# A change to a kernel

A Trainium2 kernel in raw Bass. Each change is traced through the code before it is run; then its result is given, and at the end why.

## The inputs

The reference program's inputs, by name, type and shape:

~~~text
x: float32 [128, 32, 128]
cond_2048: float32 [128, 256]
L0_cond_W_in: float32 [512, 128]
L0_cond_W_conv: float32 [256, 1, 4]
L0_cond_b_conv: float32 [256]
L0_cond_ln_g: float32 [256]
L0_cond_ln_b: float32 [256]
L0_cond_W_xproj: float32 [48, 256]
L0_cond_W_dt: float32 [16, 16]
L0_cond_b_dt: float32 [16]
L0_cond_A_log: float32 [16]
L0_cond_D: float32 [256]
L0_cond_W_out: float32 [128, 256]
L0_ffn_Wqkv: float32 [6, 128, 3072]
L0_ffn_q_scale: float32 [6, 64]
L0_ffn_k_scale: float32 [6, 64]
L0_ffn_Wo: float32 [6, 1024, 128]
L0_ffn_ln_g: float32 [6, 128]
L0_ffn_ln_b: float32 [6, 128]
L0_ffn_W1: float32 [6, 128, 682]
L0_ffn_b1: float32 [6, 682]
L0_ffn_W2: float32 [6, 341, 128]
L0_ffn_b2: float32 [6, 128]
~~~

## The kernel

This version passes the check below. Parts that the changes do not touch are left out, as marked.

~~~python
from contextlib import ExitStack
import numpy as np
import concourse.bass as bass
from concourse import mybir
F32 = mybir.dt.float32
BF16 = mybir.dt.bfloat16
F32R = mybir.dt.float32r
ALU = mybir.AluOpType
ACT = mybir.ActivationFunctionType
AX = mybir.AxisListType
P = 128
B, S, DM = 128, 32, 128
# ... lines 13 to 16 left out
DEPTH, HEADS, DH = 6, 16, 64
INNER = HEADS * DH
# ... lines 19 to 21 left out
TILE_B = P // S
# ... lines 23 to 28 left out
HP = HEADS // 2
# ... lines 30 to 36 left out
def wait_for(eng, sem, count):
    if isinstance(count, int) and count <= 0:
        return
    eng.wait_ge(sem, count)
def cond_block(nc, d, res):
    with ExitStack() as ctx:
        def sb(name, shape, dt=F32):
            return ctx.enter_context(nc.sbuf_tensor(name, shape, dt))
# ... lines 45 to 114 left out
        with nc.Block() as block:
            @block.sync
            def _(sp):
# ... lines 118 to 131 left out
            def _(pool):
# ... lines 133 to 148 left out
            def _(pe):
# ... lines 150 to 193 left out
            def _(act):
                act.wait_ge(set_up, 1)
                act.copy(winT[:].rearrange("m r p -> m (r p)"), ptr[:]).then_inc(set_up_used, 1)
                act.wait_ge(set_up, 2)
                act.copy(woutT[:].rearrange("p f m -> p (f m)"), pconv[:, 0:2 * P]).then_inc(set_up_used, 1)
                act.copy(proj_w[:, :, 0:2 * DS],
# ... lines 200 to 202 left out
                act.copy(proj_w[:, :, 2 * DS:NPROJ], pgate[:, 0:2 * DS].rearrange("p (f n) -> p f n", f=2))\
                    .then_inc(set_up_used, 1)
                def xT_copy(t, k):
# ... lines 206 to 209 left out
                    act.copy(xT_ring[:, k, :], ptr[:, 0:P]).then_inc(xT_ready, 1)
# ... lines 211 to 248 left out
            def _(dve):
# ... lines 250 to 317 left out
        scan_phase(nc, ctx, sb, sem, pb, dict(ident=ident, xn=xn, gate=gate, nrm=nrm, neg_a=neg_a, proj_w=proj_w,
                                              woutT=woutT, bdt=bdt, dskip=dskip, ptr=ptr, pproj=pgate, pconv=pconv, res=res))
def scan_phase(nc, ctx, sb, sem, pb, a):
# ... lines 321 to 339 left out
    py = [pb(f"s_py{k}", [P, 512]) for k in range(2)]
# ... lines 341 to 356 left out
    live = lambda t: not isinstance(t, int) or 0 <= t < S
# ... lines 358 to 365 left out
    with nc.Block() as block:
        @block.sync
        def _(sp):
# ... lines 369 to 376 left out
        def _(pe):
# ... lines 378 to 424 left out
        def _(act):
# ... lines 426 to 437 left out
            def turn(t, k):
# ... lines 439 to 444 left out
                if live(t + 2):
                    act.wait_ge(xT_done, t + 3)
                    wait_for(act, proj_done, t + 2)
                    act.copy(xnT[:].rearrange("p f b -> p (f b)"), ptr[:, 0:2 * P]).then_inc(xT_copied, 1)
                if live(t - 2):
                    act.wait_ge(zT_done, t - 1)
                    act.copy(zT[:].rearrange("p f b -> p (f b)"), pzT[:, 0:2 * P]).then_inc(zT_copied, 1)
                    act.wait_ge(out_done, t - 1)
                    act.copy(res[:].rearrange("p (b t) -> p b t", t=S)[:, :, bass.ds(t - 2, 1)],
# ... lines 454 to 456 left out
        def _(pool):
# ... lines 458 to 481 left out
                                       cm[:, 1 - k, :].unsqueeze(2).to_broadcast([P, DS, P]), ALU.mult)\
                        .then_inc(cdiag_ready, 1)
            pool.memset(ones[:], 1.0).then_inc(ones_set, 1)
            pool.wait_ge(ones_set, 1)
            pool.wait_ge(zeroed, 1)
            turns(pool, turn)
        @block.vector
        def _(dve):
            def project(t, k):
                dve.wait_ge(proj_done, t + 1)
                wait_for(dve, u_ready, NPAIR * (t - 1))
                dve.tensor_scalar(bd[:, k, :], pproj[:, 0:DS], nrm[:, bass.ds(t, 1)], None, ALU.mult)\
                    .then_inc(proj_read, 1)
                wait_for(dve, cdiag_ready, t - 1)
                dve.tensor_copy(cm[:, k, :], pproj[:, DS:2 * DS]).then_inc(proj_read, 1)
                wait_for(dve, dt_tanh, t)
                dve.tensor_tensor(dtp[:], pproj[:, 2 * DS:NPROJ], bdt[:], ALU.add).then_inc(dt_pre, 1)
            def scan(t, k):
                dve.wait_ge(decay_ready, t + 1)
                wait_for(dve, h_ready, t)
                wait_for(dve, y_done, t - 1)
                for q, (lo, hi) in enumerate(PAIRS):
                    dve.wait_ge(u_ready, NPAIR * t + q + 1)
                    for s in range(lo, hi):
                        last = dve.scalar_tensor_tensor(h[:, k, s, :], h[:, 1 - k, s, :], decay[:, k, s:s + 1],
                                                        pu[q % 2][:, s - lo, :], ALU.mult, ALU.add)
                    last.then_inc(u_read, 1)
                dve.wait_ge(u_read, NPAIR * (t + 1))
                dve.wait_ge(side_ready, t + 1)
                flat = h[:, k, :, :].rearrange("p s c -> p (s c)")
                dve.tensor_scalar(flat, flat, 10.0, -10.0, ALU.min, ALU.max).then_inc(h_ready, 1)
            def gated(t, k):
                dve.wait_ge(y_done, t + 1)
                wait_for(dve, zT_done, t - 1)
                dve.tensor_tensor(z[:, k, :], py[k][:, 0:DI], at(gate, t), ALU.mult).then_inc(z_ready, 1)
            def turn(t, k):
                if live(t):
                    scan(t, k)
                if live(t + 2):
                    project(t + 2, k)
                if live(t - 1):
                    gated(t - 1, 1 - k)
            dve.memset(h[:, 1, :, :], 0.0).then_inc(zeroed, 1)
            dve.wait_ge(zeroed, 1)
            turns(dve, turn)
def stack(nc, d, res):
    with ExitStack() as ctx:
        def sb(name, shape, dt=F32):
            return ctx.enter_context(nc.sbuf_tensor(name, shape, dt))
        def pb(name, shape):
            return ctx.enter_context(nc.psum_tensor(name, shape, F32))
        def sem(name):
            return ctx.enter_context(nc.semaphore(name))
        ident = sb("ident_sb", [P, P])
        ident_b = sb("ident_b", [P, P], BF16)
        center = sb("center_sb", [P, P])
        mean = sb("mean_sb", [P, P])
        mask_f = sb("mask_f", [P, HEADS * S])
        mask_b = sb("mask_b", [P, HEADS * S], BF16)
        rot_const = sb("rot_const", [P, 4, DH])
        eps_c = sb("eps_c", [P, 1])
        norm_c = sb("norm_c", [P, 1])
        floor_c = sb("floor_c", [P, 2])
        w_raw = sb("w_raw", [DM, 3 * INNER])
        w_hi = sb("w_hi", [DM, 3 * INNER], F32R)
        w_lo = sb("w_lo", [DM, 3 * INNER], F32R)
        wo = sb("wo", [P, HP, DM])
        w1 = sb("w1", [DM, 2 * HID])
        w2 = sb("w2", [P, 3, DM])
        b1 = sb("b1", [P, 2, 3])
        ln_par = sb("ln_par", [DM, 3])
        qk_scale = sb("qk_scale", [P, 2, DH])
        rot = sb("rot", [P, 4, DH])
        xs_hi = sb("xs_hi", [DM, GTOK], F32R)
        xs_lo = sb("xs_lo", [DM, GTOK], F32R)
        sq = sb("sq", [P, INNER])
        ss = sb("ss", [P, 2, HEADS])
        over_floor = sb("over_floor", [P, 2, HEADS])
        ln_ss = sb("ln_ss", [P, 2, HEADS])
        inv = sb("inv", [P, 2, 2, HEADS])
# ... lines 562 to 568 stand in the diff
        pr = sb("pr", [P, HEADS * S])
        den = sb("den", [P, HEADS])
        rden = sb("rden", [P, HEADS])
        prT = sb("prT", [P, HEADS * S])
        pT = sb("pT", [P, TILE_B, HEADS, S])
        oT = sb("oT", [P, 2, HP, GT, P])
        fs = sb("fs", [DM, GTOK])
        fc = sb("fc", [DM, GTOK])
        fsq = sb("fsq", [DM, GTOK])
        frs = sb("frs", [DM, GTOK])
        fn = sb("fn", [DM, GTOK])
        gt = sb("gt", [P, 3, GTOK])
        pa = [pb(f"pa{k}", [P, INNER]) for k in range(2)]
        px = pb("px", [P, INNER])
        ps = pb("ps", [P, HEADS * S])
        pg = pb("pg", [P, GTOK])
# ... lines 585 to 591 stand in the diff
        s = {n: sem(n) for n in names}
        heads = lambda ap: ap.rearrange("p (h e) -> p h e", e=DH)
        halves = lambda ap: ap.rearrange("p (h f e) -> p h f e", f=2, e=DH // 2)
        keys = lambda ap: ap.rearrange("p (h j) -> p h j", j=S)
        over = lambda ap, n: ap.unsqueeze(2).to_broadcast([P, ap.shape[1], n])
        per_head = lambda ap: ap.unsqueeze(1).to_broadcast([P, HEADS, ap.shape[1]])
        def late(copy, dst, src):
            dst = dst.rearrange("p (b t) -> p b t", t=S)
            src = src.rearrange("p (b t) -> p b t", t=S)
            return copy(dst[:, :, 1:S], src[:, :, 0:S - 1])
        def group_steps(eng, body, new_layer):
            new_layer(0)
            body(0)
            body(1)
            with eng.Fori(2, GROUPS) as g:
                body(g)
            for l in range(1, DEPTH):
                new_layer(l)
                with eng.Fori(0, GROUPS) as g:
                    body(g + l * GROUPS)
            body(NG)
            body(NG + 1)
        def tile(i, j, back):
            n = i * GT + j - back
            return n, (j - back) % GT, not isinstance(i, int) or 0 <= n < NT
        def group(i, back):
            g = i - back
            return g, not isinstance(i, int) or 0 <= g < NG
        HALF_TOK = 2 * P
        with nc.Block() as block:
            @block.sync
            def _(sp):
                for dst, name in ((ident, "ident"), (center, "center"), (mean, "mean"), (mask_f, "mask")):
                    sp.dma_start(dst[:], d[name]).then_inc(s["const_loaded"], 16)
                sp.dma_start(rot_const[:].rearrange("p a e -> p (a e)"), d["rot"]).then_inc(s["const_loaded"], 16)
                def of(name, l):
                    ap = d[name][bass.ds(l, 1)]
                    return ap.rearrange("o a b -> (o a) b") if len(ap.shape) == 3 else ap
                def load_qkv(l):
                    sp.dma_start(w_raw[:], of("Wqkv", l)).then_inc(s["wqkv_loaded"], 16)
                def load_scales(l):
                    for c, name in enumerate(("q_scale", "k_scale")):
                        sp.dma_start(qk_scale[:, c, :], of(name, l).to_broadcast([P, DH]))\
                            .then_inc(s["qk_scale_loaded"], 16)
                def load_wo(l):
                    sp.dma_start(wo[:], of("Wo", l).rearrange("(h p) m -> p h m", p=P)).then_inc(s["wo_loaded"], 16)
                def load_ffn(l):
                    sp.dma_start(w1[:], of("W1", l)).then_inc(s["ffn_loaded"], 16)
                    w2_l, b1_l = of("W2", l), of("b1", l)
                    two = 2 * P
                    sp.dma_start(w2[:, 0:2, :], w2_l[0:two, :].rearrange("(h p) m -> p h m", p=P))\
                        .then_inc(s["ffn_loaded"], 16)
                    sp.dma_start(w2[0:HID - two, 2, :], w2_l[two:HID, :]).then_inc(s["ffn_loaded"], 16)
                    for c in range(2):
                        at = c * HID
                        sp.dma_start(b1[:, c, 0:2], b1_l[:, at:at + two].rearrange("o (h p) -> p (o h)", p=P))\
                            .then_inc(s["ffn_loaded"], 16)
                        sp.dma_start(b1[0:HID - two, c, 2:3], b1_l[:, at + two:at + HID].rearrange("o p -> p o"))\
                            .then_inc(s["ffn_loaded"], 16)
                    for c, name in enumerate(("ffn_ln_g", "ffn_ln_b", "b2")):
                        sp.dma_start(ln_par[:, c:c + 1], of(name, l).rearrange("o p -> p o"))\
                            .then_inc(s["ffn_loaded"], 16)
                load_qkv(0)
                load_scales(0)
                load_wo(0)
                load_ffn(0)
                def body(i):
                    for j in range(GT):
                        n, _, live = tile(i, j, 3)
                        if live:
                            sp.wait_ge(s["turned"], n + 1)
                            wait_for(sp, s["pv_done"], n)
                            for b in range(TILE_B):
# ... lines 665 to 670 stand in the diff
                    sp.wait_ge(s["rot_ready"], ROT_OPS * l)
                    load_scales(l)
                for i in range(NG + 1):
                    body(i)
                    l, g = divmod(i, GROUPS)
                    if 0 < l < DEPTH and g == 0:
                        sp.wait_ge(s["wo_done"], i)
                        load_wo(l)
                    if 0 < l < DEPTH and g == 1:
                        sp.wait_ge(s["res_ready"], l * GROUPS + GROUPS)
                        load_ffn(l)
                    if l + 1 < DEPTH and g == 1:
                        load_next(l + 1)
            @block.tensor
            def _(pe):
                def project(i, j, c, full):
                    u = 3 * j
                    if j == 0:
                        pe.wait_ge(s["w_lo_ready"], 3 * (i // GROUPS) + c + 1)
                    for half in range(2):
                        at = slice(c * INNER + half * 512, c * INNER + half * 512 + 512)
                        for k, (x, w) in enumerate(((xs_hi, w_hi), (xs_hi, w_lo), (xs_lo, w_hi))):
                            last = pe.matmul(pa[(u + c) % 2][:, half * 512:half * 512 + 512], x[:, j * P:(j + 1) * P],
                                             w[:, at], start=(k == 0), stop=(k == 2))
                    last.then_inc(s[full], 1)
                def project_q(i, j):
                    n, j, live = tile(i, j, 0)
                    if live:
                        if j % 2 == 0:
                            pe.wait_ge(s["xs_ready"], 4 * i + j + 2)
                        wait_for(pe, s["sin_k"], n)
                        wait_for(pe, s["cos_k"], n)
                        project(i, j, 0, "q_full")
                def project_k(i, j):
                    n, j, live = tile(i, j, 0)
                    if live:
                        wait_for(pe, s["v_out"], n)
                        project(i, j, 1, "k_full")
                def project_v(i, j):
                    n, j, live = tile(i, j, 0)
                    if live:
                        pe.wait_ge(s["sin_q"], n + 1)
                        pe.wait_ge(s["cos_q"], n + 1)
                        project(i, j, 2, "v_full")
                def transposes(j, c, done):
                    for hp in range(HP):
                        last = pe.transpose(px[:, hp * P:(hp + 1) * P], qk_r[:, j % 2, c, hp * P:(hp + 1) * P], ident[:])
                    last.then_inc(s[done], 1)
                def transpose_q(i, j):
                    n, j, live = tile(i, j, 1)
                    if live:
                        pe.wait_ge(s["rot_q"], n + 1)
                        wait_for(pe, s["pv_out"], n - 2)
                        transposes(j, 0, "tq_done")
                def transpose_k(i, j):
                    n, j, live = tile(i, j, 1)
                    if live:
                        pe.wait_ge(s["norm_k"], n + 1)
                        pe.wait_ge(s["tq_out"], n + 1)
                        transposes(j, 1, "tk_done")
                def scores(i, j):
                    n, j, live = tile(i, j, 2)
                    if live:
# ... lines 734 to 746 stand in the diff
                    if live:
# ... lines 748 to 754 stand in the diff
                            at = (h % 2) * DH
                            last = pe.matmul(px[at:at + DH, (h // 2) * P:(h // 2 + 1) * P],
                                             v[:, j, h * DH:(h + 1) * DH], pT[:, :, h, :], start=True, stop=True,
                                             skip_group_check=True)
                        last.then_inc(s["pv_done"], 1)
                def project_out(i, lo, hi):
                    g, live = group(i, 1)
                    if live:
                        if lo == 0:
                            pe.wait_ge(s["pv_out"], GT * (g + 1))
                            pe.wait_ge(s["wo_loaded"], (g // GROUPS + 1) * 16)
                            wait_for(pe, s["res_ready"], g + GROUPS)
                        for hp in range(lo, hi):
                            heads_out = oT[:, bass.ds(g % 2, 1), hp, :, :].rearrange("p o t n -> p (o t n)")
                            last = pe.matmul(pg[:], wo[:, hp, :], heads_out, start=(hp == 0), stop=(hp == HP - 1))
                        if hi == HP:
                            last.then_inc(s["wo_done"], 1)
                def subtract_mean(i):
                    g, live = group(i, 2)
                    if live:
                        pe.wait_ge(s["fs_ready"], 2 * (g + 1))
                        pe.wait_ge(s["res_attn"], g + 1)
                        pe.matmul(pg[:], center[:], fs[:], start=True, stop=True).then_inc(s["center_done"], 1)
                def variance(i):
                    g, live = group(i, 2)
                    if live:
                        pe.wait_ge(s["fsq_ready"], g + 1)
                        pe.matmul(pg[:], mean[:], fsq[:], start=True, stop=True).then_inc(s["var_done"], 1)
                def gate_block(i, k):
                    g, live = group(i, 2)
                    if live:
                        if k == 0:
                            pe.wait_ge(s["fn_ready"], g + 1)
                            pe.wait_ge(s["ffn_loaded"], (g // GROUPS + 1) * FFN_DMAS * 16)
                        else:
                            pe.wait_ge(s["gate_out"], 3 * g + k)
                        at, m = HBLK[k]
                        pe.matmul(pg[0:m, :], w1[:, HID + at:HID + at + m], fn[:], start=True, stop=True)\
                            .then_inc(s["gate_done"], 1)
                def a_block(i, k):
                    g, live = group(i, 2)
                    if live:
                        if k == 0:
                            pe.wait_ge(s["gate_out"], 3 * g + 3)
                        else:
                            pe.wait_ge(s["h_ready"], 3 * g + k)
                        at, m = HBLK[k]
                        pe.matmul(pg[0:m, :], w1[:, at:at + m], fn[:], start=True, stop=True).then_inc(s["a_done"], 1)
                def down(i):
                    g, live = group(i, 2)
                    if live:
                        pe.wait_ge(s["h_ready"], 3 * g + 3)
                        for k, (at, m) in enumerate(HBLK):
                            last = pe.matmul(pg[:], w2[0:m, k, :], gt[0:m, k, :], start=(k == 0), stop=(k == 2))
# ... lines 809 to 816 stand in the diff
                            a_block(i, 1)
                        transpose_q(i, j)
                        if j == 1:
                            gate_block(i, 1)
                        if j == 0:
                            subtract_mean(i)
                        if j == 2:
                            a_block(i, 2)
                        project_k(i, j)
                        if j == 3:
                            project_out(i, 0, HP // 2)
                        transpose_k(i, j)
                        if j == 3:
                            project_out(i, HP // 2, HP)
                        if j == 1:
                            gate_block(i, 2)
                        if j == 2:
                            down(i)
                        if j == 0:
                            variance(i)
                        project_v(i, j)
                        weigh_values(i, j)
                        if j == 1:
                            a_block(i, 0)
                pe.wait_ge(s["const_loaded"], 5 * 16)
                pe.wait_ge(s["mask_ready"], 2)
                pe.wait_ge(s["zeroed"], 10)
                group_steps(pe, body, lambda l: None)
            @block.scalar
            def _(act):
                def square_q(i, j):
                    n, j, live = tile(i, j, 0)
                    if live:
                        act.wait_ge(s["q_full"], n + 1)
                        wait_for(act, s["sum_k"], n)
                        act.activation(sq[:], pa[(3 * j) % 2][:], ACT.Square).then_inc(s["sq_q"], 1)
                def square_k(i, j):
                    n, j, live = tile(i, j, 0)
                    if live:
                        act.wait_ge(s["k_full"], n + 1)
                        act.wait_ge(s["sum_q"], n + 1)
                        act.activation(sq[:], pa[(3 * j + 1) % 2][:], ACT.Square).then_inc(s["sq_k"], 1)
                def copy_v(i, j):
                    n, j, live = tile(i, j, 0)
                    if live:
                        act.wait_ge(s["v_full"], n + 1)
                        wait_for(act, s["pv_done"], n - 3)
                        act.copy(v[:, j, :], pa[(3 * j + 2) % 2][:]).then_inc(s["v_out"], 1)
                def floor_norms(i, j):
                    n, j, live = tile(i, j, 0)
                    if live:
                        act.wait_ge(s["sum_q"], n + 1)
                        act.wait_ge(s["sum_k"], n + 1)
                        act.activation(over_floor[:], ss[:], ACT.Relu, scale=2.0 ** NORM_SHIFT, bias=floor_c[:, 0:1])\
                            .then_inc(s["floored"], 1)
                def log_norms(i, j):
                    n, j, live = tile(i, j, 0)
                    if live:
                        act.wait_ge(s["floored"], n + 1)
                        act.activation(ln_ss[:], over_floor[:], ACT.Ln, bias=floor_c[:, 1:2]).then_inc(s["ln_done"], 1)
                def inverse_norms(i, j):
                    n, j, live = tile(i, j, 0)
                    if live:
                        act.wait_ge(s["ln_done"], n + 1)
                        wait_for(act, s["scaled"], n - 1)
                        wait_for(act, s["norm_k"], n - 1)
                        act.activation(inv[:, j % 2, :, :], ln_ss[:], ACT.Exp, scale=-0.5, bias=norm_c[:])\
                            .then_inc(s["inv_ready"], 1)
                def copy_qT(i, j):
                    n, j, live = tile(i, j, 1)
                    if live:
                        act.wait_ge(s["tq_done"], n + 1)
                        wait_for(act, s["scores_done"], n)
                        act.copy(qT[:].rearrange("p h n -> p (h n)"), px[:]).then_inc(s["tq_out"], 1)
                def copy_kT(i, j):
# ... lines 892 to 901 stand in the diff
                        act.wait_ge(s["scaled"], n + 1)
                        wait_for(act, s["turned"], n)
                        act.activation(pr[:], sm[:], ACT.Exp, scale=QK_SCALE).then_inc(s["exp_done"], 1)
                def copy_oT(i, j):
                    n, k, live = tile(i, j, 3)
                    if live:
                        g = i + (j - 3) // GT
                        act.wait_ge(s["pv_done"], n + 1)
                        if k == 0:
                            wait_for(act, s["wo_done"], g - 1)
                        act.copy(oT[:, bass.ds(g % 2, 1), :, k, :].rearrange("p o h n -> p (o h) n"),
                                 px[:].rearrange("p (h n) -> p h n", n=P)).then_inc(s["pv_out"], 1)
                def gate_bias(i, k):
                    g, live = group(i, 2)
                    if live:
                        m = HBLK[k][1]
                        act.wait_ge(s["gate_done"], 3 * g + k + 1)
                        act.activation(gt[0:m, k, :], pg[0:m, :], ACT.Identity, bias=b1[0:m, 1, k:k + 1])\
                            .then_inc(s["gate_out"], 1)
                def gelu(i):
                    g, live = group(i, 2)
                    if live:
                        act.wait_ge(s["gate_out"], 3 * g + 3)
                        act.activation(gt[:], gt[:], ACT.Gelu).then_inc(s["gelu_done"], 1)
                        act.preload_act_table_set(EXP_LN)
                def shift_hi(i, back, half):
                    g, live = group(i, back)
                    if live:
                        at = bass.ds((g % GROUPS) * GTOK + half * HALF_TOK, HALF_TOK)
                        to = slice(half * HALF_TOK, (half + 1) * HALF_TOK)
                        act.wait_ge(s["res_ready"], g + 1)
                        wait_for(act, s["v_full"], g * GT - 2 * (1 - half))
                        act.copy(xs_hi[0:64, to], res[0:64, at]).then_inc(s["xs_hi_ready"], 1)
                        late(act.copy, xs_hi[64:P, to], res[64:P, at]).then_inc(s["xs_hi_ready"], 1)
                def shift_ffn(i):
                    g, live = group(i, 1)
                    if live:
                        at = g % GROUPS * GTOK
                        act.wait_ge(s["res_attn"], g + 1)
                        wait_for(act, s["center_done"], g)
                        act.copy(fs[0:64, :], res[0:64, bass.ds(at, GTOK)]).then_inc(s["fs_ready"], 1)
                        late(act.copy, fs[64:P, :], res[64:P, bass.ds(at, GTOK)]).then_inc(s["fs_ready"], 1)
                def centre(i):
                    g, live = group(i, 2)
                    if live:
                        act.wait_ge(s["center_done"], g + 1)
                        act.copy(fc[:], pg[:]).then_inc(s["fc_ready"], 1)
                        act.wait_ge(s["fc_ready"], g + 1)
                        act.activation(fsq[:], fc[:], ACT.Square).then_inc(s["fsq_ready"], 1)
                def log_variance(i):
                    g, live = group(i, 2)
                    if live:
                        act.wait_ge(s["var_done"], g + 1)
                        act.activation(frs[:], pg[:], ACT.Ln, bias=eps_c[:]).then_inc(s["fln_done"], 1)
                def inverse_deviation(i):
                    g, live = group(i, 2)
                    if live:
                        act.wait_ge(s["fln_done"], g + 1)
                        act.activation(pg[:], frs[:], ACT.Exp, scale=-0.5).then_inc(s["frs_ready"], 1)
                def scale_shift(i):
                    g, live = group(i, 2)
                    if live:
                        act.wait_ge(s["ffn_loaded"], (g // GROUPS + 1) * FFN_DMAS * 16)
                        act.wait_ge(s["fn_mul"], g + 1)
                        act.activation(fn[:], fn[:], ACT.Identity, scale=ln_par[:, 0:1], bias=ln_par[:, 1:2])\
                            .then_inc(s["fn_ready"], 1)
                def new_layer(l):
                    act.wait_ge(s["wqkv_loaded"], 16 * (l + 1))
                    wait_for(act, s["v_full"], l * TILES)
                    for c in range(3):
                        at = slice(c * INNER, (c + 1) * INNER)
                        act.copy(w_hi[:, at], w_raw[:, at]).then_inc(s["w_hi_ready"], 1)
                def body(i):
                    for j in range(GT):
                        if j == 1:
                            gate_bias(i, 0)
                        square_q(i, j)
                        copy_qT(i, j)
                        if j == 1:
                            gate_bias(i, 1)
# ... lines 982 to 1012 left out
            def _(dve):
# ... lines 1014 to 1026 left out
                def times_sin(i, j, c, sq_sem, rotated, sin):
                    n, j, live = tile(i, j, 0)
                    if live:
# ... lines 1030 to 1032 left out
                        dve.tensor_tensor(halves(qk_t[:, c, :]), halves(pa[(3 * j + c) % 2][:])[:, :, ::-1, :],
                                          table.unsqueeze(1).to_broadcast([P, HEADS, 2, DH // 2]), ALU.mult)\
                            .then_inc(s[sin], 1)
                def turn_probs(i, j):
                    n, j, live = tile(i, j, 3)
                    if live:
                        dve.wait_ge(s["probs_done"], n + 1)
                        wait_for(dve, s["pT_loaded"], 16 * TILE_B * n)
                        dve.transpose(prT[:], pr[:]).then_inc(s["turned"], 1)
                def maximum(i, j):
                    n, j, live = tile(i, j, 1)
                    if live:
                        dve.wait_ge(s["scores_done"], n + 1)
# ... lines 1046 to 1089 left out
                def new_layer(l):
                    for c in range(3):
                        at = slice(c * INNER, (c + 1) * INNER)
# ... lines 1093 to 1096 left out
                def body(i):
                    for j in range(GT):
# ... lines 1099 to 1105 left out
                        times_sin(i, j, 0, "sq_q", "rot_q", "sin_q")
                        times_cos(i, j, 0, "sq_q", "tq_done", "cos_q")
                        sum_squares(i, j, 1, "sq_k", "sum_k")
                        times_cos(i, j, 1, "sq_k", "tk_done", "cos_k")
                        if j == 3:
                            add_attention(i)
                        times_sin(i, j, 1, "sq_k", "rot_k", "sin_k")
# ... lines 1113 to 1131 left out
            def _(pool):
                def shift_lo(i, back, half):
                    g, live = group(i, back)
                    if live:
                        at = bass.ds((g % GROUPS) * GTOK + half * HALF_TOK, HALF_TOK)
                        to = slice(half * HALF_TOK, (half + 1) * HALF_TOK)
                        chunk = 2 * g + half
# ... lines 1139 to 1153 left out
                def norm_keys(i, j):
                    n, j, live = tile(i, j, 1)
                    if live:
                        pool.wait_ge(s["rot_k"], n + 1)
                        pool.wait_ge(s["inv_ready"], n + 1)
                        k_r = heads(qk_r[:, j % 2, 1, :])
                        pool.tensor_tensor(k_r, k_r, over(inv[:, j % 2, 1, :], DH), ALU.mult).then_inc(s["norm_k"], 1)
# ... lines 1161 to 1173 left out
                def new_layer(l):
                    pool.wait_ge(s["qk_scale_loaded"], 32 * (l + 1))
                    wait_for(pool, s["cos_k"], l * TILES)
                    wait_for(pool, s["sin_k"], l * TILES)
                    for c in range(2):
# ... lines 1179 to 1181 left out
                        for f in range(2):
                            to, frm = slice(f * DH // 2, (f + 1) * DH // 2), slice((1 - f) * DH // 2, (2 - f) * DH // 2)
                            pool.tensor_tensor(rot[:, 2 * c + 1, to], rot_const[:, 2 * c + 1, to], sc[:, frm], ALU.mult)\
                                .then_inc(s["rot_ready"], 1)
                def body(i):
                    for j in range(GT):
                        rotate(i, j, 0, "cos_q", "sin_q", "rot_q")
# ... lines 1189 to 1192 left out
                        rotate(i, j, 1, "cos_k", "sin_k", "rot_k")
# ... lines 1194 to 1196 left out
                pool.memset(kT[:], 0.0).then_inc(s["zeroed"], 1)
# ... lines 1198 to 1205 left out
def add_input(nc, d, res):
    with ExitStack() as ctx:
        def sb(name, shape):
            return ctx.enter_context(nc.sbuf_tensor(name, shape, F32))
# ... lines 1210 to 1219 left out
        with nc.Block() as block:
            @block.sync
            def _(sp):
# ... lines 1223 to 1230 left out
            def _(pe):
# ... lines 1232 to 1239 left out
            def _(dve):
# ... lines 1241 to 1260 left out
def _shape_constants():
# ... lines 1262 to 1266 left out
    half = np.arange(0, DH, 2, dtype=f)
    inv_freq = f(1) / np.power(f(10000), half / f(DH))
    t = np.arange(S, dtype=f)
    freqs = t[:, None] * inv_freq[None, :]
    scale = ((half + f(0.4 * DH)) / f(1.4 * DH))[None, :] ** ((t - f(S // 2)) / f(S // 2))[:, None]
# ... lines 1272 to 1291 left out
~~~

## The check

Each version is built for the chip and then run in the instruction-level simulator with its race detector on. The run must end, and the outputs must be finite and agree with the reference within bounds. A version can fail by a data race, a semaphore race, a deadlock, NaN or inf, wrong values, a read of memory that it has not written, or a refusal by the build. The simulator fills memory that was never written with NaN and refuses most reads of bytes that still belong to an earlier tile.

## Change 1, to the kernel above

~~~diff
--- before.py
+++ after.py
@@ -562,7 +562,8 @@
         qk_r = sb("qk_r", [P, 2, 2, INNER])
         qk_t = sb("qk_t", [P, 2, INNER])
         qT = sb("qT", [P, HP, P])
-        kT = sb("kT", [P, HP, TILE_B, 2, S])
+        k_both = sb("k_both", [P, HP, P])
+        kT = sb("kT", [P, 2, HP, TILE_B, S])
         v = sb("v", [P, GT, INNER])
         top = sb("top", [P, HEADS])
         sm = sb("sm", [P, HEADS * S])
@@ -585,7 +586,7 @@
         names = """const_loaded mask_ready zeroed wqkv_loaded wo_loaded ffn_loaded
             qk_scale_loaded rot_ready w_hi_ready w_lo_ready xs_hi_ready xs_ready q_full k_full v_full
             sq_q sq_k sum_q sum_k floored ln_done inv_ready
-            cos_q cos_k sin_q sin_k rot_q rot_k norm_k tq_done tq_out tk_done tk_out v_out
+            cos_q cos_k sin_q sin_k rot_q rot_k norm_k tq_done tq_out tk_done tk_out kT_loaded v_out
             scores_done top_done sub_done scaled exp_done den_done rden_done probs_done turned pT_loaded pv_done pv_out
             wo_done res_attn fs_ready center_done fc_ready fsq_ready var_done fln_done frs_ready fn_mul fn_ready
             gate_done gate_out gelu_done a_done h_ready w2_done res_ready""".split()
@@ -665,6 +666,14 @@
                                 rows = slice(b * S, (b + 1) * S)
                                 sp.dma_start(pT[rows, b, :, :].rearrange("p h i -> p (h i)"), prT[rows, :])\
                                     .then_inc(s["pT_loaded"], 16)
+                        n, _, live = tile(i, j, 1)
+                        if live:
+                            sp.wait_ge(s["tk_out"], n + 1)
+                            wait_for(sp, s["scores_done"], n)
+                            for half in range(2):
+                                rows = slice(half * DH, (half + 1) * DH)
+                                sp.dma_start(kT[rows, half].rearrange("p h b j -> p (h b j)"),
+                                             k_both[rows].rearrange("p h n -> p (h n)")).then_inc(s["kT_loaded"], 16)
                 def load_next(l):
                     sp.wait_ge(s["w_lo_ready"], 3 * l)
                     load_qkv(l)
@@ -734,13 +743,12 @@
                         wait_for(pe, s["sub_done"], n)
                         pe.matmul(ps[:], ident_b[:], mask_b[:], start=True, stop=False, skip_group_check=True)
                         pe.wait_ge(s["tq_out"], n + 1)
-                        pe.wait_ge(s["tk_out"], 2 * (n + 1))
+                        pe.wait_ge(s["kT_loaded"], 32 * (n + 1))
                         for hp in range(HP):
                             for b in range(TILE_B):
                                 rows = slice(b * S, (b + 1) * S)
                                 last = pe.matmul(ps[rows, hp * 2 * S:(hp + 1) * 2 * S], qT[:, hp, rows],
-                                                 kT[:, hp, b, :, :].rearrange("p h j -> p (h j)"), start=False,
-                                                 stop=True, skip_group_check=True)
+                                                 kT[:, :, hp, b, :], start=False, stop=True, skip_group_check=True)
                         last.then_inc(s["scores_done"], 1)
                 def weigh_values(i, j):
                     n, j, live = tile(i, j, 3)
@@ -748,7 +756,7 @@
                         pe.wait_ge(s["pT_loaded"], 16 * TILE_B * (n + 1))
                         pe.wait_ge(s["v_out"], n + 1)
                         if not isinstance(n, int) or n + 2 < NT:
-                            pe.wait_ge(s["tk_out"], 2 * (n + 3))
+                            pe.wait_ge(s["tk_out"], n + 3)
                         else:
                             pe.wait_ge(s["pv_out"], n)
                         for h in range(HEADS):
@@ -809,8 +817,8 @@
                         last.then_inc(s["w2_done"], 1)
                 def body(i):
                     for j in range(GT):
+                        project_q(i, j)
                         scores(i, j)
-                        project_q(i, j)
                         if j == 1:
                             gate_block(i, 0)
                         if j == 2:
@@ -892,10 +900,8 @@
                     n, j, live = tile(i, j, 1)
                     if live:
                         act.wait_ge(s["tk_done"], n + 1)
-                        for half in range(2):
-                            rows = slice(half * DH, (half + 1) * DH)
-                            act.copy(kT[rows, :, :, half, :].rearrange("p h b j -> p (h b) j"),
-                                     px[rows, :].rearrange("p (h j) -> p h j", j=S)).then_inc(s["tk_out"], 1)
+                        wait_for(act, s["kT_loaded"], 32 * n)
+                        act.copy(k_both[:].rearrange("p h n -> p (h n)"), px[:]).then_inc(s["tk_out"], 1)
                 def exponentials(i, j):
                     n, j, live = tile(i, j, 2)
                     if live:
~~~

### Trace

1. The diff, hunk by hunk.
- SBUF: adds `k_both` [P, HP, P] fp32 (4096 B per partition). `kT` becomes [P, 2, HP, TILE_B, S], still 8192 B.
- Names: adds semaphore `kT_loaded`.
- SP: adds two DMAs per tile, `k_both` to `kT`, behind `tk_out` and `scores_done`.
- `scores`: waits `kT_loaded` and reads a strided moving operand.
- `weigh_values`: `tk_out` now counts one per tile.
- PE body: `project_q` goes before `scores`.
- `copy_kT`: one ACT copy into `k_both`, behind `kT_loaded`.

2. Space. The printed tiles of `stack`, with HID near 341, come to about 178 KB. `res` over 4096 tokens adds 16384 B, and `k_both` brings the total to about 198.9 KB. The Trainium skill's SBUF page gives about 208 KiB (212992 B) usable, so some 14 KB remain, though anything allocated outside the printed code is unseen.

3. Shapes. `kT[rows, half]` is [64, 8, 4, 32], flattened to 1024 elements. `k_both[rows]` is [64, 8, 128], also 1024. Column `h*128 + b*32 + j` agrees on both sides. Both start at partition 0 or 64, with partitions in dim 0.

4. Matmul operand. `kT[:, :, hp, b, :]` is [128, 2, 32] with steps 1024 and 1, giving 64 columns for the output `ps[rows, hp*64:(hp+1)*64]`. A split free pattern against a flat output also stands in `weigh_values`, whose `pT[:, :, h, :]` is [128, 4, 32] for 128 columns. The first 32 columns see half 0 (rows 0..63 filled) and the next 32 see half 1 (rows 64..127 filled), as the block layout did before.

5. Are the other halves written? `pool.memset(kT[:], 0.0)` covers all 8192 B. Could it land after the first DMA? PE waits `zeroed` 10 before any step, and the first DMA follows `tk_done`, then `tk_out` 1. The chain Pool, PE, ACT, SP orders the memset first. The DMAs touch only [0:64, 0] and [64:128, 1], so the zeros survive.

6. `kT` reuse. For tile n, SP has `sp.wait_ge(s["tk_out"], n + 1)` and `wait_for(sp, s["scores_done"], n)`. Tile 0 skips the second; tile 1 waits until the scores of tile 0 are done. The reader waits 32, then 64, and at the last tile 32*NT. Two DMAs share the semaphore, but each wait is for the whole total, and tile n+1's pair cannot be issued until `scores_done` n+1, which needed 32*(n+1). No later increments can fill in for an unfinished DMA.

7. `k_both` reuse. ACT waits `kT_loaded` 32*n before writing tile n, so both DMA reads of tile n-1 have completed. The copy writes all 1024 columns on all partitions, so nothing unwritten is read.

8. `px` reuse. Formerly the `tk_out` wait in `scores` protected the first `transpose_q` calls. At step 2, `scores` of tile 0 waits `kT_loaded` 32, which implies `tk_out` 1, and still stands before `transpose_q` of tile 1. In `weigh_values` of tile n, `tk_out` n+3 means tile n+2 was copied out, with one increment per copy: tile 0 waits 3, a middle tile 40 waits 43, tile NT-3 waits NT. The last two wait `pv_out` n. The count is consistent.

9. `pa` under the moved `project_q`. At j=1 it writes `pa[1]`, last used by k of j=0 (`(0+1)%2`); at j=0 it writes `pa[0]`, used by k of j=3 (10 % 2). Its waits `sin_k` n and `cos_k` n cover the DVE reads, and ACT's square comes before them through `sq_k`. No order was borrowed from `scores`.

10. Does the move deadlock against DVE? At step t DVE runs `maximum` for tile t-1, whose scores are PE step t+1. `project_q` there now comes first and needs `sin_k` and `cos_k` of tile t. If `maximum` stood before `times_sin` k, the two would block each other. The printed run from `times_sin` q to `times_sin` k has no `maximum` in it. Placing it before `times_sin` q would already block the passing version, because `project_v` at step t waits `sin_q` t+1 before PE can reach step t+1. So `maximum` stands after `times_sin` k, and both signals come first.

11. Does SP's order close a cycle? SP step t first waits `turned` for tile t-3, then issues `kT` for tile t-1, which the scores at PE step t+1 need. Were `turn_probs(t-3)` after `maximum(t-1)` on DVE, this would hang. But `weigh_values` at PE step t already needs that turn, ahead of the scores at t+1, so the passing order has the turn first.

12. ACT at step t waits for tile t-2's DMAs, issued at SP step t-1 after `scores_done` t-2, that is PE step t-1. No forward edge appears.

13. SP's weight waits. After body i SP may wait `wo_done` i or `res_ready`. All `kT` loads through tile 4i+2 are already issued. The next, tile 4i+3, serves scores at PE step 4i+5, which is behind `weigh_values` at step 4i+4 that already needs the next SP body. That blocking point is no earlier than before.

14. `xs_ready` under the move. `project_q` at PE step 4g needs chunk 2g. ACT's body opens with `square_q`, so its shift belongs to an earlier step, where printed waits on scores reach only tile t-2. Pool's call of `shift_lo` is in left-out lines. Should it follow work on tile t-1's scores in the same step, a hang would result; the printed lines do not show that.

15. Tail. SP runs i up to NG, and at i=NG only j=0 is live for back 1, tile NT-1. Every tile gets its pair, and `scores` of NT-1 at body NG, j=1 finds 32*NT.

16. Weighing. The riskiest new access is the DMA write of `kT` beside the PE reads, closed by `wait_for(sp, s["scores_done"], n)` and the `kT_loaded` wait. The remaining doubt is the moved `project_q` against Pool's unseen order. No fault follows from the printed lines, so the forecast is a pass.

Verdict before the run: it passes the check (chance of passing: 80 in 100).

### Result

The version deadlocked.

~~~text
DeadlockException: Deadlock detected!
simulate(): machine quiescent with 18 timeline(s) still parked — deadlock:
  Core 0: DVE waits for PE, PE waits for DVE.
  The program has branches, so an instruction said to be still to come may never run.
  Core 0: DVE is stuck at I-10849 (TensorReduce, kernel.py:1052): scores_done (Sem193) is 30 and must be >= 31. PE I-5542 (Matmult, kernel.py:750) would add 1, but comes 41 instructions after I-5495, where PE is stuck; 21 more instructions would add to it.
  Core 0: PE is stuck at I-5495 (Matmult, kernel.py:702): w_lo_ready (Sem167) is 3 and must be >= 4. DVE I-10853 (TensorTensor, kernel.py:1100) would add 1, but comes 3 instructions after I-1084
~~~

## Trying a fix

DVE waits for `scores_done` 31, the scores of tile 30: its `maximum` has back 1, hence i=7, j=3. PE's `scores` has back 2 and reaches that tile at i=8, j=0, a new layer. There the change put `project_q` first, whose `project` waits `w_lo_ready` 3*1+0+1 = 4. The count is 3. The increment likely comes from DVE's `new_layer(1)`, which `group_steps` puts after body 7 and so behind the stuck `maximum`; the message is cut in that instruction's number. The moved `project_q` closes the circle. A repair can issue tile 30's scores before the weight wait. Only j=0 has that wait, so only j=0 needs the old order; j=1 to 3 keep the new one. No other printed call waits on the new layer's `w_lo_ready` ahead of tile 30's scores.

~~~diff
--- before.py
+++ after.py
@@ -818,6 +818,9 @@
                 def body(i):
                     for j in range(GT):
+                        if j == 0:
+                            scores(i, j)
                         project_q(i, j)
-                        scores(i, j)
+                        if j > 0:
+                            scores(i, j)
                         if j == 1:
                             gate_block(i, 0)
~~~

At i=8, j=0 PE issues tile 30's scores first, DVE finishes body 7 and can reach `new_layer(1)`. No count or tile changes. The `kT_loaded` handshake already ran through tile 30, and `project_q` at j=2 passed its `xs_ready` wait in all groups of the first layer. What remains is a left-out Pool, ACT or DVE order at the layer start, or a race in later steps that the deadlock hid. Both look unlikely. Chance of passing: 90 in 100.

The patched version passed the check.

The run confirms the cure; the patched version was not run on a chip. At j = 0 PE gives up the new order, which `project_q(i, j)` keeps at j = 1 to 3. By the code, mending only the first group of each layer would do, since later groups ask for a count already reached; that was not run. The forecast's "already ran through tile 30" holds only for the load. PE had passed `weigh_values` of tile 28, which needs `tk_out` 31 and SP's `pT` loads at i=7, j=3, and `scores_done` 30 then let SP load tile 30. PE's own wait for `kT_loaded` 32*31 had not run: `scores_done` 30 covers tiles 0 to 29.

## Why change 1 failed

A queue runs in program order, so a wait put first also holds back whatever stands behind it, here work that the producer of the awaited signal still needs. This comes from the code.

Before the change `scores` stood ahead of the weight wait in each body, so DVE could end a layer's last body even while PE waited for new weights.

A chip would hang as well. The Trainium skill's hang page names unsatisfiable waits as a cause, and its PSUM page has MATMULs start and complete in program order. The chip case was not run.

The trace in hindsight. Step 9 went wrong in its last sentence. It says of `project_q` "Its waits `sin_k` n and `cos_k` n cover the DVE reads", which is true of `pa`, but then "No order was borrowed from `scores`", which is false. It took the `pa` index from `project` but passed over the `w_lo_ready` wait there. Step 10 repeated the gap: it tested `project_q` against `maximum` only through `sin_k` and `cos_k`, inside a steady step. Step 13 looked at weights only on SP's queue.

DVE's `new_layer` loops over three weight parts, and SP's `sp.wait_ge(s["w_lo_ready"], 3 * l)` confirms three per layer. The line that raises `w_lo_ready` is left out. The message places it on DVE at line 1100 of the changed file, which is line 1094 of the first listing, inside `new_layer`. A hand run across the layer boundary would have raised the question of this cycle.

Step 14 asked the right kind of question, but only of `xs_ready` and its producers on ACT and Pool; the patched version, which keeps the new order at j = 2, passed. Step 12's claim that no forward edge appears holds for the ACT and DMA waits it lists. Step 16's pass does not follow.

To carry over. When a block is moved ahead of another on an engine's queue, list every wait inside its helpers, including those taken only at j == 0, and run the layer boundary by hand: the producer's `new_layer` may sit behind work that needs the block now issued second.
